# A change to a kernel

A Trainium2 kernel in raw Bass. Each change is traced through the code before it is run; then its result is given, and at the end why.

## The inputs

From the reference program:

~~~python
kernel_name = 'mk_gnn_ffn_d2_gnn_r8_62f190'
~~~

The reference program's inputs, by name, type and shape:

~~~text
x: float32 [6250, 256]
src: int32 [100000]
dst: int32 [100000]
edge_attr_256: float32 [100000, 256]
L0_gnn_W_f: float32 [256, 128]
L0_gnn_a_src_f: float32 [4, 32]
L0_gnn_a_dst_f: float32 [4, 32]
L0_gnn_b_f: float32 [128]
L0_gnn_W_b: float32 [256, 128]
L0_gnn_a_src_b: float32 [4, 32]
L0_gnn_a_dst_b: float32 [4, 32]
L0_gnn_b_b: float32 [128]
L0_gnn_W_fuse: float32 [256, 256]
L0_gnn_b_fuse: float32 [256]
L0_gnn_gamma: float32 [256]
L0_gnn_beta: float32 [256]
L0_gnn_run_mean: float32 [256]
L0_gnn_run_var: float32 [256]
L0_ffn_Wg: float32 [256, 8]
L0_ffn_bg: float32 [8]
L0_ffn_W1: float32 [8, 256, 512]
L0_ffn_b1: float32 [8, 512]
L0_ffn_W2: float32 [8, 512, 256]
L0_ffn_b2: float32 [8, 256]
L1_gnn_Wq: float32 [256, 256]
L1_gnn_bq: float32 [256]
L1_gnn_Wk: float32 [256, 256]
L1_gnn_bk: float32 [256]
L1_gnn_Wv: float32 [256, 256]
L1_gnn_bv: float32 [256]
L1_gnn_We: float32 [256, 256]
L1_gnn_Ws: float32 [256, 256]
L1_gnn_bs: float32 [256]
L1_ffn_W_fx: float32 [256, 512]
L1_ffn_b_fx: float32 [512]
L1_ffn_W_x: float32 [256, 512]
L1_ffn_b_x: float32 [512]
L1_ffn_W_slice: float32 [64, 64]
L1_ffn_b_slice: float32 [64]
L1_ffn_W_q: float32 [64, 64]
L1_ffn_W_k: float32 [64, 64]
L1_ffn_W_v: float32 [64, 64]
L1_ffn_W_out: float32 [512, 256]
L1_ffn_b_out: float32 [256]
L1_ffn_temperature: float32 [1, 8, 1, 1]
~~~

## The kernel

This version passes the check below. Parts that the changes do not touch are left out, as marked.

~~~python
import concourse.bass as bass
from concourse import mybir
from contextlib import ExitStack
FP32 = mybir.dt.float32
BF16 = mybir.dt.bfloat16
I32 = mybir.dt.int32
ALU = mybir.AluOpType
ACT = mybir.ActivationFunctionType
AX = mybir.AxisListType
P = 128
N, D = 6250, 256
E = 100000
NI = -(-N // P)
NG, GT = 7, 7
assert NG * GT == NI
B = 8
T = 784
EP = P * T
NBLK = T // B
LO = 64
KEYS = P * LO
H, C = 8, 32
DEN, MX = H * C, H * C + H
SW = H * C + 2 * H
TW = 136
BIG = 1.0e30
LN_EPS = BN_EPS = 1e-5
EXP = 8
HID = 512
PARTS = (2, 3, 2)
TILES = [0]
# ... lines 32 to 35 left out
class Chip:
# ... lines 37 to 48 left out
    def alone(self, eng):
        eng.sem_inc(self.placed, 1)
# ... lines 51 to 63 left out
def over_groups(eng, prepare, step):
    prepare(0, 0)
    with eng.Fori(0, NG // 2) as i:
        for par in range(2):
            step(i * 2 + par, par, True)
    step(NG - 1, 0, False)
# ... lines 70 to 79 left out
    tt, ts = c.nc.vector.tensor_tensor, c.nc.vector.tensor_scalar
# ... lines 81 to 96 left out
def count_targets(c):
    nc, A = c.nc, c.A
    U = 2
    key, rec = c.key, c.rec
    with ExitStack() as s:
        sb = lambda n, shape, dt=FP32: s.enter_context(nc.sbuf_tensor(n, shape, dt))
# ... lines 103 to 106 left out
        with ExitStack() as s1:
            sb1 = lambda n, shape, dt=FP32: s1.enter_context(nc.sbuf_tensor(n, shape, dt))
            sem = c.semaphores(s1, "h_")
            pb = lambda n: s1.enter_context(nc.psum_tensor(n, [P, 512], FP32))
# ... lines 111 to 114 left out
            junk, tot, offs = sb1("h_junk", [P, P]), sb1("h_tot", [P, 1]), sb1("h_offs", [P, 1])
# ... lines 116 to 124 left out
            xT = sb1("t_xT", [P, 2, 2, GT * P])
            row = sb1("t_row", [P, 2, 2, GT, TW])
            psT = [pb("t_psT0"), pb("t_psT1")]
# ... lines 128 to 134 left out
            vin, root, xr, tr, tc, mm, oc = (sem("t_" + n) for n in ("vin", "root", "xr", "tr", "tc", "mm", "oc"))
# ... lines 136 to 183 left out
            def _(v):
# ... lines 185 to 204 left out
                def count(n):
# ... lines 206 to 232 left out
            def _(act):
# ... lines 234 to 244 left out
                def turned(g):
# ... lines 246 to 263 left out
            def _(pe):
                pe.wait_ge(const_made, 1)
                nc.tensor.matmul(psH[:, 0:LO], c.zrow[:, 0:P], c.zrow[:, 0:LO], start=True, stop=False)
                def count(n):
# ... lines 268 to 351 left out
        def rank_pass(k, rec_out):
            with ExitStack() as s2:
                sb2 = lambda n, shape, dt=FP32: s2.enter_context(nc.sbuf_tensor(f"s{k}_{n}", shape, dt))
                sem = c.semaphores(s2, f"s{k}_")
                pb = lambda n, shape=(P, 512), dt=FP32: s2.enter_context(nc.psum_tensor(f"s{k}_{n}", list(shape), dt))
# ... lines 357 to 362 left out
                rank = sb2("rank", [P, 3, B])
                pos = sb2("pos", [P, U, B], I32)
                row = sb2("row", [P, U, B, 4], I32)
                psT = [pb(f"psT{u}", (P, 1024), BF16) for u in range(U)]
# ... lines 367 to 485 left out
def exchange(c, v, src, dst, k, j):
    tt = c.nc.vector.tensor_tensor
    blocks = SORT_W >> k
    groups = (1 << k) // (2 * j)
    pairs = src[:].rearrange("p (g two j) -> p g two j", two=2, j=j)
# ... lines 491 to 496 left out
        last = tt(large, lo, hi, ALU.max)
    elif j == 1 or groups == 1 or blocks == 2:
        split = lambda a: a.rearrange("p (m d g) j -> p m d g j", d=2, g=groups)
        whole = dst[:]
        turned = lambda at, step: bass.AP(whole.tensor, at, [whole.ap[0]] + [
# ... lines 502 to 504 left out
        last = tt(turned(j, n - j), trim(lo), trim(hi), ALU.max)
# ... lines 506 to 514 left out
        last = exchange(c, v, cur, other, k, 1 << e)
# ... lines 516 to 521 left out
        sb = lambda n, shape, dt=FP32: s.enter_context(nc.sbuf_tensor(f"a0_{n}", shape, dt))
        sem = c.semaphores(s, "a0_")
# ... lines 524 to 554 left out
def graph_passes(c):
    nc, A = c.nc, c.A
    U, G, HH = 2, 16, 4
# ... lines 558 to 561 left out
    with ExitStack() as s:
        sb = lambda n, shape, dt=FP32: s.enter_context(nc.sbuf_tensor(f"g_{n}", shape, dt))
        sem = c.semaphores(s, "g_")
# ... lines 565 to 579 left out
        junk, tot, offs, ends = sb("junk", [P, P]), sb("tot", [P, 1]), sb("offs", [P, 1]), sb("ends", [P, 2, LO], I32)
# ... lines 581 to 647 left out
        def _(pool):
            nc.gpsimd.iota(coli[:], [[1, P]], base=0, channel_multiplier=0)
            nc.gpsimd.iota(rowi[:], [[0, 1]], base=0, channel_multiplier=1).then_inc(places, 1)
            for blk in range(NB):
# ... lines 652 to 665 left out
                for j in range(G):
                    t = (blk % HALF) * G + j
                    at_, tab = (c.rec[:, t, 1:2], c.t1) if blk < HALF else (c.dst_of[:, t:t + 1], c.t2)
# ... lines 669 to 814 left out
        def _(act):
            act.sem_inc(act_st, 1)
            for blk in range(NB):
# ... lines 818 to 822 left out
                nc.scalar.activation(pw[:, :, 0:G], cw[:, 1, :, 1:G1], ACT.Copy).then_inc(pwd, 1)
                nc.scalar.activation(fx.rearrange("p (h k) b -> p h k b", k=C),
                                     cw[:, 0, :, :].unsqueeze(2).to_broadcast([P, HH, C, G1]), ACT.Copy).then_inc(fxd, 1)
# ... lines 826 to 831 left out
                nc.scalar.activation(st[:, u, :, DN:MM].rearrange("p b h -> p h b"), den[:, :, 1:G1],
                                     ACT.Copy).then_inc(act_mt, 1)
                act.wait_ge(std, blk + 1)
                nc.scalar.activation(wv[:, :, 0], wv[:, :, G], ACT.Copy)
                nc.scalar.activation(st[:, u, :, 0:P], wv[:, :, 1:G1].rearrange("p n b -> p b n"),
                                     ACT.Copy).then_inc(act_st, 1)
        @block.tensor
        def _(pe):
# ... lines 840 to 846 left out
            nc.tensor.matmul(spare[0][:, 0:LO], c.zrow[:, 0:P], c.zrow[:, 0:LO], start=False, stop=True).then_inc(hd, 1)
# ... lines 848 to 863 left out
def order_attributes(c):
    nc, A = c.nc, c.A
    U = 2
    with ExitStack() as s:
        sb = lambda n, shape, dt=FP32: s.enter_context(nc.sbuf_tensor("o_" + n, shape, dt))
        sem = c.semaphores(s, "o_")
        idx, rows = sb("idx", [P, U, B, 4], I32), sb("rows", [P, U, B, D])
# ... lines 871 to 874 left out
        def _(pool):
            with pool.If(c.flag_on(pool) > 0):
                with pool.Fori(0, NBLK // U) as i:
                    for u in range(U):
# ... lines 879 to 883 left out
                        for j in range(B):
                            pool.indirect_dma_start(rows[:, u, j, :], None, A["edge_attr_256"],
                                                    bass.IndirectOffsetOnAxis(ap=idx[:, u, j, 2:3], axis=0)).then_inc(got[u], 16)
        @block.sync
        def _(sp):
            with sp.If(c.flag_on(sp) > 0):
                sp.sem_inc(free, U)
                with sp.Fori(0, NBLK // U) as i:
                    for u in range(U):
                        sp.wait_ge(got[u], (i + 1) * (16 * B))
                        sp.dma_start(c.ea_sorted.rearrange("(p t) w -> p (t w)", p=P)[:, bass.ds((i * U + u) * (B * D), B * D)],
                                     rows[:, u, :, :]).then_inc(so[u], 16)
                        sp.wait_ge(so[u], (i + 1) * 16)
                        sp.sem_inc(free, 1)
def edge_pass(c):
    nc, A = c.nc, c.A
    U = 2
    B1 = B + 1
    state = c.state1
    with ExitStack() as s:
# ... lines 904 to 910 stand in the diff
        psT = [pb(f"psT{n}") for n in range(4)]
        psE = s.enter_context(nc.psum_tensor("e1_psE", [P, 4 * 512], FP32))
        parted, parted_next = sb("parted", [P, U, H, B1]), sb("parted_next", [P, U, H, B1])
        kept_h, kept = sb("kept_h", [P, U, H, B1]), sb("kept", [P, U, B])
        at, mt, top, ex, cw, den = (sb(n, [P, H, B1]) for n in ("at", "mt", "top", "ex", "cw", "den"))
        wv, before = sb("wv", [P, B, D]), sb("before", [P, D])
# ... lines 917 to 920 left out
        gq, eg, so = [gq0, gq1], [eg0, eg1], [so0, so1]
        gkv = [[sem(f"gkv{u}{half}") for half in range(2)] for u in range(U)]
        q_used = sem("q_used")
        marked, act_mt = sem("marked"), sem("act_mt")
# ... lines 925 to 927 left out
        def _(sp):
# ... lines 929 to 932 left out
            sp.sem_inc(free, 1)
            unsorted = c.flag_on(sp)
            def load_attributes(b, u):
                at_ = bass.ds(b * (B * D), B * D)
                rows = lambda a: a.rearrange("(p t) w -> p (t w)", t=T)[:, at_]
                with sp.If(unsorted > 0):
                    sp.dma_start(ea[0:112, u, :, :], rows(c.ea_sorted[0:112 * T, :])).then_inc(eg[u], 16)
                    sp.dma_start(ea[112:P, u, :, :], rows(c.ea_sorted[112 * T:EP, :])).then_inc(eg[u], 16)
                with sp.Else():
                    sp.dma_start(ea[0:112, u, :, :], rows(A["edge_attr_256"][0:112 * T, :])).then_inc(eg[u], 16)
                    sp.dma_start(ea[112:P, u, :, :], rows(c.ea_tail)).then_inc(eg[u], 16)
            def store(i, u):
# ... lines 945 to 950 left out
                sp.sem_inc(free, 1)
# ... lines 952 to 963 left out
        def _(pool):
            pairs = c.q.rearrange("(r two) d -> r (two d)", two=2)
            for blk in range(NBLK):
                u = blk % U
                if blk >= U:
                    pool.wait_ge(used, blk - U + 1)
                    c.alone(pool)
                for b in range(B):
                    t = blk * B + b
                    pool.indirect_dma_start(kv[:, u, b, :], None, c.kv, bass.IndirectOffsetOnAxis(
                        ap=c.rec[:, t, 1:2], axis=0)).then_inc(gkv[u][b // 4], 16)
                if blk >= U:
                    pool.wait_ge(q_used, blk - U + 1)
                    c.alone(pool)
# ... lines 978 to 984 stand in the diff
            nc.vector.memset(st[:, :, :, 0:MX], 0.0)
            nc.vector.memset(st[:, :, :, MX:SW], -BIG)
# ... lines 987 to 994 left out
            v.sem_inc(ed, 4)
            with v.Fori(0, NBLK // U) as i:
                for u in range(U):
                    blk = i * U + u
# ... lines 999 to 1007 stand in the diff
                        q4 = q[:, u, 2 * half:2 * half + 2, :].rearrange("p m n -> p (m n)")
                        v4 = kv[:, u, 4 * half:4 * half + 4, D:2 * D]
                        v.wait_ge(ep, blk * 4 + 2 * half + 2)
# ... lines 1011 to 1013 left out
                    v.sem_inc(used, 1)
                    nc.vector.tensor_reduce(at[:, :, 1:B1].rearrange("p h b -> p b h"),
                                            q[:, u, :, :].rearrange("p m (j h k) -> p (m j) h k", j=2, k=C), AX.X,
# ... lines 1017 to 1020 left out
                    by_head = lambda a: a.rearrange("p (h k) -> p h k", k=C)
                    of_head = lambda b: cw[:, :, b].unsqueeze(2).to_broadcast([P, H, C])
# ... lines 1023 to 1026 left out
                    tt(ex[:], at[:], top[:], ALU.subtract).then_inc(exd, 1)
# ... lines 1028 to 1046 left out
            c.alone(v)
# ... lines 1048 to 1050 left out
        def _(act):
            def transposed_attributes(blk):
                for m in range(4):
                    act.wait_ge(tp, blk * 4 + m + 1)
                    nc.scalar.activation(eaT[:, m, :, :, :].rearrange("p a b c -> p (a b c)"), psT[m][:, :],
                                         ACT.Copy).then_inc(tcp, 1)
            def mark_segments(blk, u):
                at_ = bass.ds(blk * B, B)
                to_heads = lambda a: a[:, at_].unsqueeze(1).to_broadcast([P, H, B])
# ... lines 1060 to 1067 stand in the diff
                act.wait_ge(exd, blk + 1)
                nc.scalar.activation(cw[:].rearrange("p h b -> p (h b)"), ex[:].rearrange("p h b -> p (h b)"),
                                     ACT.Exp).then_inc(cwd, 1)
                act.wait_ge(dnd, blk + 1)
                act.wait_ge(free, blk + 1)
                nc.scalar.activation(st[:, u, :, MX:SW].rearrange("p b h -> p h b"), top[:, :, 1:B1], ACT.Copy)
                nc.scalar.activation(st[:, u, :, DEN:MX].rearrange("p b h -> p h b"), den[:, :, 1:B1],
                                     ACT.Copy).then_inc(act_mt, 1)
# ... lines 1076 to 1115 left out
def join_tails(c, layer, other_loads=None):
# ... lines 1117 to 1120 left out
    with ExitStack() as s:
        sb = lambda n, shape, dt=FP32: s.enter_context(nc.sbuf_tensor(f"j{layer}_{n}", shape, dt))
        sem = c.semaphores(s, f"j{layer}_")
        pb = lambda n: s.enter_context(nc.psum_tensor(f"j{layer}_{n}", [P, 512], FP32))
        nxt = sb("nxt", [P, nd], I32)
        last, opened, key, first, before = (sb(n, [P, nd]) for n in ("last", "open", "key", "first", "before"))
        same, pen = sb("same", [P, nd, P]), sb("pen", [P, nd, P])
# ... lines 1128 to 1140 left out
        keyed, found, fetched, counted, weighed, powers, joined, stored = (sem(n) for n in (
# ... lines 1142 to 1154 left out
        def _(pool):
            nc.gpsimd.iota(nth[:], [[0, 1]], base=1, channel_multiplier=1,
                           allow_small_or_imprecise_dtypes=True).then_inc(counted, 1)
            pool.wait_ge(keyed, 1)
            for d in range(nd):
                ends = c.ends[d][1].rearrange("(k a) -> k a", a=1)
                pool.indirect_dma_start(rowof[:, d:d + 1], None, ends,
                                        bass.IndirectOffsetOnAxis(ap=kidx[:, d:d + 1], axis=0)).then_inc(found, 16)
            pool.wait_ge(found, 16 * nd)
            c.alone(pool)
            for d in range(nd):
                pool.indirect_dma_start(row[:, d, :], None, states[d][0:EP + 1, :],
                                        bass.IndirectOffsetOnAxis(ap=rowof[:, d:d + 1], axis=0)).then_inc(fetched, 16)
# ... lines 1168 to 1265 left out
def combine_directions(c):
    nc, A = c.nc, c.A
    HH, ROW = 4, P + 8
    with ExitStack() as s:
        sb = lambda n, shape, dt=FP32: s.enter_context(nc.sbuf_tensor(f"c0_{n}", shape, dt))
        sem = c.semaphores(s, "c0_")
        pb = lambda n: s.enter_context(nc.psum_tensor(f"c0_{n}", [P, 512], FP32))
        endn = sb("endn", [P, 2, NI], I32)
        rows, own = sb("rows", [P, 2, 2, GT, ROW]), sb("own", [P, 2, 2, GT, TW])
# ... lines 1275 to 1280 left out
        psT = [pb("psT0"), pb("psT1")]
        psF = [pb(f"psF{n}") for n in range(GT - 1)]
        ends_in, ld, var_in, var_out, ready, shift, shifted = (sem(n) for n in (
            "ends_in", "ld", "var_in", "var_out", "ready", "shift", "shifted"))
        got, own_in = [sem("got0"), sem("got1")], [sem("own0"), sem("own1")]
        used, xd, fd, catd, tr, tc, mm, fs = (sem(n) for n in ("used", "xd", "fd", "catd", "tr", "tc", "mm", "fs"))
# ... lines 1287 to 1379 left out
            def step(g, par, ahead):
                if ahead:
                    weigh(g + 1, 1 - par)
                fuse(g)
# ... lines 1384 to 1393 left out
            def step(g, par, ahead):
                if ahead:
                    exps(g + 1, 1 - par)
                for j in range(GT):
                    act.wait_ge(tr, g * GT + j + 1)
                    nc.scalar.activation(cT[:, :, j * P:(j + 1) * P],
                                         psT[j % 2][:, 0:2 * P].rearrange("p (k n) -> p k n", k=2), ACT.Copy).then_inc(tc, 1)
# ... lines 1401 to 1410 left out
            def step(g, par, ahead):
                pe.wait_ge(catd, g + 1)
                for j in range(GT):
                    if j >= 2:
                        pe.wait_ge(tc, g * GT + j - 1)
                    for k in range(2):
                        last = nc.tensor.transpose(psT[j % 2][:, k * P:(k + 1) * P], num[:, par, j, k * P:(k + 1) * P], c.ident[:])
                    last.then_inc(tr, 1)
                for j in range(GT):
                    pe.wait_ge(tc, g * GT + j + 1)
                    pe.wait_ge(fs, g * GT + (GT if j == 0 else j + 1 if j < GT - 1 else GT + 1))
                    for k in range(2):
                        last = nc.tensor.matmul(home(j), cT[:, k, j * P:(j + 1) * P], wf[:, k, :],
                                                start=(k == 0), stop=(k == 1))
                    last.then_inc(mm, 1)
# ... lines 1426 to 1448 left out
def experts(c):
    nc, A = c.nc, c.A
    HC = HID // P
    NT, R3 = TILES[-1], 3
    with ExitStack() as s:
        sb = lambda n, shape, dt=FP32: s.enter_context(nc.sbuf_tensor("m_" + n, shape, dt))
        sem = c.semaphores(s, "m_")
        pb = lambda n: s.enter_context(nc.psum_tensor("m_" + n, [P, 512], FP32))
# ... lines 1457 to 1464 left out
        xT = part(3 * D, 2 * D).rearrange("p (u k n) -> p u k n", u=2, k=2)
# ... lines 1466 to 1471 left out
        gate, rank = sb("gate", [P, GT, EXP]), sb("rank", [P, GT, EXP])
# ... lines 1473 to 1483 left out
        which = sb("which", [P, NT])
# ... lines 1485 to 1487 left out
        ld, ldw, lw, vin, root, xr, tr, tc, gd, md, cd, off, ready, rowr = (sem(n) for n in (
# ... lines 1489 to 1491 left out
        sc, fg = [sem(f"sc{r}") for r in range(4)], [sem(f"fg{r}") for r in range(4)]
# ... lines 1493 to 1497 left out
        at_slot = lambda i, k: bass.IndirectOffsetOnAxis(ap=slot[:, i, k:k + 1], axis=0)
# ... lines 1499 to 1561 left out
        def _(v):
            tt, ts, copy = nc.vector.tensor_tensor, nc.vector.tensor_scalar, nc.vector.tensor_copy
            def normalize(g):
# ... lines 1565 to 1574 left out
                if g >= 2:
                    v.wait_ge(tr, (g - 1) * GT)
                v.drain()
                for j in js:
                    ts(xln[:, g % 2, j - g * GT, :], col(j), mv[:, j, 0:1], rstd[:, j:j + 1],
                       ALU.subtract, ALU.mult).then_inc(xr, 1)
            def choose(g):
# ... lines 1582 to 1598 left out
                ts(mask[n][:, :, o:o + GT].rearrange("p e i -> p i e"), rank[:], 1.5, None, ALU.is_lt).then_inc(md, 1)
            def slots(n):
# ... lines 1601 to 1639 left out
            def place(i):
                if i >= 4:
                    v.wait_ge(sc[i % 4], 32 * (i // 4))
                ts(placed[:, i % 4, :], col(i), mv[:, i, 0:1], rstd[:, i:i + 1], ALU.subtract, ALU.mult).then_inc(rowr, 1)
# ... lines 1644 to 1664 left out
            for n in range(1, len(PARTS)):
                slots(n)
            expert = {}
            def turned_rows(t):
                v.wait_ge(xtd, t + 1)
                if t >= 2:
                    v.wait_ge(hd, t - 1)
                copy(xT[:, t % 2, :, :].rearrange("p k n -> p (k n)"), psX[t % 2][:, 0:D]).then_inc(xtc, 1)
            v.wait_ge(ldw, 64 * EXP)
            v.wait_ge(ready, len(PARTS))
            turned_rows(0)
            for t in range(NT + 2):
                if t < NT:
                    expert[t] = v.value_load(table[0:1, t:t + 1], min_val=0, max_val=EXP - 1)
                    v.wait_ge(hd, t + 1)
# ... lines 1680 to 1693 stand in the diff
                    i = first_col[n] + t - TILES[n + 1] - 6
                    if first_col[n] <= i < first_col[n + 1]:
                        finish(i)
            for i in range(first_col[-2], NI):
# ... lines 1698 to 1700 left out
        def _(act):
            for g in range(NG):
# ... lines 1703 to 1706 left out
                for j in range(GT):
                    act.wait_ge(tr, g * GT + j + 1)
                    nc.scalar.activation(xTr[:, g % 2, :, j * P:(j + 1) * P],
                                         psX[j % 2][:, 0:2 * P].rearrange("p (k n) -> p k n", k=2), ACT.Copy).then_inc(tc, 1)
            for t in range(NT + 1):
# ... lines 1712 to 1714 left out
                if t >= 1:
# ... lines 1716 to 1718 left out
                    nc.scalar.activation(hT[:, (t - 1) % 2, :, :].rearrange("p k n -> p (k n)"), psHT[(t - 1) % 2][:, :],
                                         ACT.Copy).then_inc(htc, 1)
        @block.tensor
        def _(pe):
            mm, turn = nc.tensor.matmul, nc.tensor.transpose
            pe.wait_ge(ld, 32)
            def count(n):
# ... lines 1726 to 1728 left out
            for g in range(NG):
                for j in range(GT):
# ... lines 1731 to 1735 left out
                    last.then_inc(tr, 1)
# ... lines 1737 to 1748 left out
            def turn_rows(t):
                pe.wait_ge(lx[t % R3], 16 * (t // R3 + 1))
                if t >= 2:
                    pe.wait_ge(xtc, t - 1)
                for k in range(2):
                    last = turn(psX[t % 2][:, k * P:(k + 1) * P], rows_in[:, t % R3, k * P:(k + 1) * P], c.ident[:])
                last.then_inc(xtd, 1)
# ... lines 1756 to 1758 left out
            turn_rows(0)
            for t in range(NT + 2):
                if t < NT:
# ... lines 1762 to 1765 left out
                    for k in range(2):
                        last = mm(psH[t % 2][:, :], xT[:, t % 2, k, :], w1[:, bass.ds(expert[t] * (2 * HID) + k * HID, HID)],
                                  start=(k == 0), stop=(k == 1))
                    last.then_inc(hd, 1)
                if 1 <= t <= NT:
                    pe.wait_ge(gl, t)
                    if t >= 3:
                        pe.wait_ge(htc, t - 2)
# ... lines 1774 to 1781 stand in the diff
                    if y >= 2:
                        pe.wait_ge(yb, y - 1)
                    for k in range(HC):
# ... lines 1785 to 1790 stand in the diff
        sb = lambda n, shape, dt=FP32: s.enter_context(nc.sbuf_tensor("q_" + n, shape, dt))
        sem = c.semaphores(s, "q_")
        pb = lambda n: s.enter_context(nc.psum_tensor("q_" + n, [P, 512], FP32))
# ... lines 1794 to 1810 stand in the diff
        @block.sync
        def _(sp):
            for n, (wn, bn) in enumerate((("Wq", "bq"), ("Wk", "bk"), ("Wv", "bv"), ("Ws", "bs"))):
                sp.dma_start(wall[:, :, n * D:(n + 1) * D], A["L1_gnn_" + wn].rearrange("(k p) n -> p k n", p=P)).then_inc(ld, 16)
# ... lines 1815 to 1821 stand in the diff
                sp.wait_ge(rows, g + 1)
                sp.dma_start(c.kv.rearrange("(p i) w -> p (i w)", i=NI)[:, bass.ds(g * (2 * GT * D), 2 * GT * D)],
                             kvrow[:, par]).then_inc(st[par], 16)
            over_groups(sp, lambda g, par: None, step)
            sp.wait_ge(st0, 16 * (NG // 2 + 2))
            sp.wait_ge(st1, 16 * (NG // 2 + 1))
            sp.wait_ge(ends_in, 32)
        @block.gpsimd
# ... lines 1830 to 1848 stand in the diff
            nc.vector.memset(zeros[:], 0.0)
            v.wait_ge(starts_in, 16)
            ts(some[:], start[:], EP, None, ALU.is_lt)
            v.drain()
            nc.vector.tensor_tensor_scan(rank[:], some[:], zeros[:], 0.0, ALU.add, ALU.add)
            v.drain()
            nc.vector.tensor_copy(tot[:], rank[:, NI - 1:NI]).then_inc(counted, 1)
            v.drain()
            tt(rank[:], rank[:], some[:], ALU.subtract)
            v.wait_ge(summed, 1)
            nc.vector.tensor_copy(offs[:], psN[:, 0:2])
            v.wait_ge(numbered, 1)
            v.drain()
            ts(rank[:], rank[:], offs[:, 0:1], None, ALU.add)
            ts(ids[:], ids[:], offs[:, 1:2], None, ALU.add)
            v.drain()
            tt(ids[:], ids[:], rank[:], ALU.subtract)
            v.drain()
            tt(rank[:], rank[:], ids[:], ALU.subtract)
            v.drain()
            tt(rank[:], rank[:], some[:], ALU.mult)
# ... lines 1870 to 1877 stand in the diff
            v.drain()
            def prepare(g, par):
                normalize_group(c, v, w, xln, g, vin, root, xr)
            def step(g, par, ahead):
                if ahead:
                    v.wait_ge(tr, (g + 1) * GT)
                    prepare(g + 1, 1 - par)
                v.wait_ge(st[par], turns(g, par, 16))
                v.wait_ge(q_free, g + 1)
# ... lines 1887 to 1912 stand in the diff
            nc.tensor.matmul(psN[:, 0:1], c.triT[:], tot[:], start=True, stop=True)
            nc.tensor.matmul(psN[:, 1:2], c.one[:, 0:1].to_broadcast([P, P]), tot[:], start=True, stop=True).then_inc(summed, 1)
            pe.wait_ge(turned, 1)
            def turn(g, j):
# ... lines 1917 to 1919 left out
                for k in range(2):
                    last = nc.tensor.transpose(psT[j % 2][:, k * P:(k + 1) * P], xln[:, j, k * P:(k + 1) * P], c.ident[:])
                last.then_inc(tr, 1)
            def prepare(g, par):
                for j in range(GT):
                    turn(g, j)
            def step(g, par, ahead):
                pe.wait_ge(tc, (g + 1) * GT)
                for j in range(GT):
                    pe.wait_ge(od, g * GT + j + (1 if j else 2))
                    for n in range(2):
                        for k in range(2):
                            last = nc.tensor.matmul(psO[j % 2][n][:, :], xT[:, par, k, j * P:(j + 1) * P],
                                                    wall[:, k, n * 512:(n + 1) * 512], start=(k == 0), stop=(k == 1))
                    last.then_inc(mm, 1)
                    if ahead and j:
                        turn(g + 1, j - 1)
                if ahead:
                    turn(g + 1, GT - 1)
            pe.sem_inc(od, 2)
            over_groups(pe, prepare, step)
def reload_edges(c):
    nc = c.nc
    with ExitStack() as s:
        sb = lambda n, shape, dt=FP32: s.enter_context(nc.sbuf_tensor("r_" + n, shape, dt))
        sem = c.semaphores(s, "r_")
        opens, zeros, count = (sb(n, [P, T]) for n in ("opens", "zeros", "count"))
        prev, tot, offs = sb("prev", [P, 1], I32), sb("tot", [P, 1]), sb("offs", [P, 1])
        psN = s.enter_context(nc.psum_tensor("r_psN", [P, 512], FP32))
        rl, prev_set, counted, summed = (sem(n) for n in ("ld", "prev_set", "counted", "summed"))
        block = s.enter_context(nc.Block())
        @block.sync
        def _(sp):
            rows = c.rec_d.rearrange("(p t) w -> p t w", p=P)
            sp.dma_start(c.rec[:], rows).then_inc(rl, 16)
            sp.wait_ge(prev_set, 1)
            with nc.allow_non_contiguous_dma("one word of each partition's last record"):
                sp.dma_start(prev[1:P, :], rows[0:P - 1, T - 1, 0:1]).then_inc(rl, 16)
            sp.wait_ge(rl, 32)
        @block.vector
        def _(v):
# ... lines 1961 to 1964 left out
            nc.vector.memset(c.same[:, 0:1], 0.0)
            nc.vector.tensor_tensor(c.same[:, 1:T], k[:, 1:T], k[:, 0:T - 1], ALU.is_equal)
# ... lines 1967 to 1969 left out
            nc.vector.tensor_tensor_scan(count[:], opens[:], zeros[:], 0.0, ALU.add, ALU.add)
            nc.vector.tensor_scalar(c.sep[:], c.same[:], 1.0, BIG, ALU.subtract, ALU.mult)
            v.drain()
            nc.vector.tensor_copy(tot[:], count[:, T - 1:T]).then_inc(counted, 1)
# ... lines 1974 to 1980 stand in the diff
            pe.wait_ge(counted, 1)
            nc.tensor.matmul(psN[:, 0:1], c.triT[:], tot[:], start=True, stop=True).then_inc(summed, 1)
SH, SG, SC = 8, 64, 64
SQ = SH * SG // P
def slice_attention(c):
    nc, A = c.nc, c.A
    ones = D
    XW = D + 1
    with ExitStack() as s:
        sb = lambda n, shape, dt=FP32: s.enter_context(nc.sbuf_tensor("f_" + n, shape, dt))
        sem = c.semaphores(s, "f_")
# ... lines 1992 to 2000 left out
        def loads(sp):
# ... lines 2002 to 2014 left out
            sp.dma_start(endn[:], c.ends[0][1][0:NI * P].rearrange("(p i) -> p i", i=NI)).then_inc(ld, 16)
# ... lines 2016 to 2065 left out
        xln, xT = sb("xln", [P, 2, GT, XW]), sb("xT", [P, 2, GT * P])
        real = sb("real", [P, NI])
        sums = sb("sums", [P, SQ, XW])
        with ExitStack() as s2:
            sb2 = lambda n, shape, dt=FP32: s2.enter_context(nc.sbuf_tensor("f2_" + n, shape, dt))
# ... lines 2071 to 2074 left out
            pb2 = lambda n: s2.enter_context(nc.psum_tensor("f2_" + n, [P, 512], FP32))
            psT = [pb2("psT0"), pb2("psT1")]
            psL = [pb2("psL0"), pb2("psL1")]
            psS = [pb2(f"psS{q}") for q in range(SQ)]
            ri, one, vin, root, xr, tr, tc, lg, lgd, ex, exd, wd, wr, wrc, acc, st, sd = (sem("2" + n) for n in (
# ... lines 2080 to 2086 left out
            def _(sp):
                sp.sem_inc(st[0], 16)
                sp.sem_inc(st[1], 16)
                def step(g, par, ahead):
                    sp.wait_ge(wrc, (g + 1) * GT)
                    sp.dma_start(c.wT[:, bass.ds(g * (SQ * GT * P), SQ * GT * P)], wtT[:, par]).then_inc(st[par], 16)
# ... lines 2093 to 2107 left out
            def _(v):
# ... lines 2109 to 2136 left out
                def prepare(g, par):
                    receive(g, par)
                    normalize_group(c, v, w, xln[:, par], g, vin, root, xr)
                    logits(g, par)
                def step(g, par, ahead):
                    if ahead:
                        receive(g + 1, 1 - par)
                        v.wait_ge(acc, g + 1)
                        normalize_group(c, v, w, xln[:, 1 - par], g + 1, vin, root, xr)
                    v.wait_ge(exd, g + 1)
                    nc.vector.tensor_reduce(dn[:], wt[:, par].rearrange("p i (h g) -> p i h g", g=SG), AX.X, ALU.add)
                    v.drain()
                    nc.vector.reciprocal(dn[:], dn[:])
                    v.drain()
                    tt(dn[:], dn[:], real[:, bass.ds(g * GT, GT)].unsqueeze(2).to_broadcast([P, GT, SH]), ALU.mult)
                    v.drain()
                    tt(hg(wt[:, par]), hg(wt[:, par]), ih(dn[:]), ALU.mult).then_inc(wd, 1)
                    if ahead:
                        logits(g + 1, 1 - par)
# ... lines 2156 to 2161 left out
            def _(act):
# ... lines 2163 to 2165 left out
                def prepare(g, par):
                    root_and_copies(c, act, w, g, vin, root, tr, tc, psT, xT)
                    exps(g, par)
                def step(g, par, ahead):
                    if ahead:
                        root_and_copies(c, act, w, g + 1, vin, root, tr, tc, psT, xT)
                    act.wait_ge(st[par], turns(g, par, 16))
                    for j in range(GT):
                        act.wait_ge(wr, g * GT + j + 1)
                        nc.scalar.activation(wtT[:, par, :, j * P:(j + 1) * P],
                                             psT[j % 2][:, :].rearrange("p (q n) -> p q n", q=SQ), ACT.Copy).then_inc(wrc, 1)
                    if ahead:
                        exps(g + 1, 1 - par)
                over_groups(act, prepare, step)
            @block.tensor
            def _(pe):
# ... lines 2182 to 2187 left out
                def prepare(g, par):
                    transposes(c, pe, xln[:, par], g, xr, tr, tc, psT)
                    for j in range(GT):
                        pe.wait_ge(tc, g * GT + j + 1)
                        pe.wait_ge(lgd, g * GT + j + (1 if j else 2))
                        for k in range(2):
                            last = mm(psL[j % 2][:, :], xT[:, k, j * P:(j + 1) * P], wc[:, k, :], start=(k == 0), stop=(k == 1))
                        last.then_inc(lg, 1)
                def step(g, par, ahead):
                    if ahead:
                        prepare(g + 1, 1 - par)
                    pe.wait_ge(wd, g + 1)
                    for j in range(GT):
                        if j >= 2:
                            pe.wait_ge(wrc, g * GT + j - 1)
                        for q in range(SQ):
                            last = nc.tensor.transpose(psT[j % 2][:, q * P:(q + 1) * P], wt[:, par, j, q * P:(q + 1) * P], c.ident[:])
                        last.then_inc(wr, 1)
                        for q in range(SQ):
                            last = mm(psS[q][:, 0:XW], wt[:, par, j, q * P:(q + 1) * P], xln[:, par, j, :], start=False, stop=False)
                    last.then_inc(acc, 1)
                    pe.wait_ge(wrc, (g + 1) * GT)
# ... lines 2210 to 2214 left out
        with ExitStack() as s3:
# ... lines 2216 to 2287 left out
            def _(v):
# ... lines 2289 to 2313 left out
                tt(at[:], h3(ps[7][0:SG, :]), hsc(mx[:]), ALU.subtract).then_inc(back, 1)
# ... lines 2315 to 2329 left out
        with ExitStack() as s4:
# ... lines 2331 to 2336 left out
            def _(sp):
                full = (P - 1) * NI
                rows = c.out[0:full, :].rearrange("(p i) d -> p (i d)", i=NI)
# ... lines 2340 to 2346 left out
                for g in range(NG):
                    sp.wait_ge(od, (g + 1) * GT)
                    cols = slice(g * GT * D, (g + 1) * GT * D)
                    for p0, p1 in slices_of(0, P - 1):
                        sp.dma_start(rows[p0:p1, cols], c.x[p0:p1, cols]).then_inc(so, 16)
# ... lines 2352 to 2383 left out
def build(nc, A, out):
    c = Chip()
    c.nc, c.A, c.out = nc, A, out
    dram = lambda n, shape, dt=FP32: nc.dram_tensor(n, shape, dt).ap()
    c.t1, c.t2 = dram("t1", (NI * P, TW)), dram("t2", (NI * P, TW))
    c.rec_d, c.key_s, c.first_s = dram("rec_d", (EP, 4), I32), dram("key_s", (EP,), I32), dram("first_s", (P, 1), I32)
    c.ends = [[dram(f"{w}_{k}", (KEYS,), I32) for w in ("start", "end")] for k in ("d", "s")]
    c.st = [dram(n, (EP + KEYS, 4)) for n in ("st_f", "st_b")]
    c.state0, c.state1 = [dram(n, (EP + 1 + P, TW)) for n in ("state_f", "state_b")], dram("state1", (EP + 1 + P, SW))
    c.ea_sorted = dram("ea_sorted", (EP, D))
# ... lines 2394 to 2400 stand in the diff
        c.ident, c.tri, c.triT, c.cols = (sb(n, [P, P]) for n in ("ident", "tri", "triT", "cols"))
        c.identb, c.colsb = sb("identb", [P, P], BF16), sb("colsb", [P, P], BF16)
        c.zrow, c.one = sb("zrow", [P, 2 * D]), sb("one", [P, 1])
        c.tail = sb("tail", [P, SW])
        c.flag, c.lastkey = sb("flag", [P, 1], I32), sb("lastkey", [P, 2], I32)
        c.placed = s.enter_context(nc.semaphore("placed"))
        edges = s.enter_context(ExitStack())
        se = lambda n, shape, dt=FP32: edges.enter_context(nc.sbuf_tensor(n, shape, dt))
        c.key, c.dig, c.places = se("key", [P, 2, T], I32), se("dig", [P, 2, 2, T + B], BF16), se("places", [P, P, B], BF16)
        c.nid, c.rec, c.sep, c.ar = se("nid", [P, LO]), se("rec", [P, T, 4], I32), se("sep", [P, T]), se("ar", [P, T, 4])
        c.dst_of, c.src_of = se("dst_of", [P, T], I32), se("src_of", [P, T], I32)
# ... lines 2412 to 2416 left out
        combine_directions(c)
        experts(c)
        layer1_tables(c)
# ... lines 2420 to 2426 stand in the diff
        edges.close()
        slice_attention(c)
_INS = [
# ... lines 2430 to 2453 left out
~~~

## The check

Each version is built for the chip and then run in the instruction-level simulator with its race detector on. The run must end, and the outputs must be finite and agree with the reference within bounds. A version can fail by a data race, a semaphore race, a deadlock, NaN or inf, wrong values, a read of memory that it has not written, or a refusal by the build. The simulator fills memory that was never written with NaN and refuses most reads of bytes that still belong to an earlier tile.

## Change 1, to the kernel above

~~~diff
--- before.py
+++ after.py
@@ -904,7 +904,6 @@
         sb = lambda n, shape, dt=FP32: s.enter_context(nc.sbuf_tensor(f"e1_{n}", shape, dt))
         sem = c.semaphores(s, "e1_")
         pb = lambda n: s.enter_context(nc.psum_tensor(f"e1_{n}", [P, 512], FP32))
-        alike = sb("alike", [P, U, B], I32)
         kv, q, ea = sb("kv", [P, U, B, 512]), sb("q", [P, U, B // 2, 2 * D]), sb("ea", [P, U, B, D])
         eaT = sb("eaT", [P, 4, 2, 2, P])
         we = sb("we", [P, 2, D])
@@ -978,7 +977,7 @@
                 for m in range(B // 2):
                     t = blk * B + 2 * m
                     pool.indirect_dma_start(q[:, u, m, :], None, pairs, bass.IndirectOffsetOnAxis(
-                        ap=c.q_of[:, t:t + 1], axis=0)).then_inc(gq[u], 16)
+                        ap=c.q_of[:, t // 2:t // 2 + 1], axis=0)).then_inc(gq[u], 16)
         @block.vector
         def _(v):
             tt, copy = nc.vector.tensor_tensor, nc.vector.tensor_copy
@@ -999,9 +998,6 @@
                     v.wait_ge(gq[u], (i + 1) * nrows)
                     v.wait_ge(marked, blk + 1)
                     copy(at[:, :, 0], mt[:, :, B])
-                    for m in range(B // 2):
-                        nc.vector.copy_predicated(q[:, u, m, D:2 * D], alike[:, u, 2 * m + 1:2 * m + 2].to_broadcast([P, D]),
-                                                  q[:, u, m, 0:D])
                     v.drain()
                     for half in range(2):
                         quad = psE[:, half * 1024:(half + 1) * 1024]
@@ -1060,8 +1056,7 @@
                 nc.scalar.activation(parted[:, u, :, 1:B1], to_heads(c.sep), ACT.Copy)
                 nc.scalar.activation(parted_next[:, u, :, 0:B], to_heads(c.sep), ACT.Copy)
                 nc.scalar.activation(kept_h[:, u, :, 1:B1], to_heads(c.same), ACT.Copy)
-                nc.scalar.activation(kept[:, u, :], c.same[:, at_], ACT.Copy)
-                nc.scalar.activation(alike[:, u, :], c.same[:, at_], ACT.Copy).then_inc(marked, 1)
+                nc.scalar.activation(kept[:, u, :], c.same[:, at_], ACT.Copy).then_inc(marked, 1)
             def one_block(blk, u, ahead, later):
                 if ahead:
                     transposed_attributes(blk + 1)
@@ -1680,14 +1675,14 @@
                     if t >= 2:
                         v.wait_ge(htd, t - 1)
                     tt(hid[:, t % 2, :], psH[t % 2][:, :], b1[:, bass.ds(expert[t] * HID, HID)], ALU.add).then_inc(hb, 1)
-                if t + 1 < NT:
-                    turned_rows(t + 1)
                 if t >= 2:
                     y = t - 2
                     v.wait_ge(yd, y + 1)
                     if y >= R3:
                         v.wait_ge(st[y % R3], 16 * (y // R3))
                     tt(rows_out[:, y % R3, :], psY[y % 2][:, 0:D], b2[:, bass.ds(expert[y] * D, D)], ALU.add).then_inc(yb, 1)
+                if t + 1 < NT:
+                    turned_rows(t + 1)
                 if t < NI - first_col[1]:
                     place(first_col[1] + t)
                 for n in range(len(PARTS) - 1):
@@ -1774,8 +1769,6 @@
                     for k in range(HC):
                         last = turn(psHT[(t - 1) % 2][:, k * P:(k + 1) * P], hid[:, (t - 1) % 2, k * P:(k + 1) * P], c.ident[:])
                     last.then_inc(htd, 1)
-                if t + 1 < NT:
-                    turn_rows(t + 1)
                 if t >= 2:
                     y = t - 2
                     pe.wait_ge(htc, y + 1)
@@ -1785,6 +1778,8 @@
                         last = mm(psY[y % 2][:, 0:D], hT[:, y % 2, k, :], w2[:, bass.ds(expert[y] * (HC * D) + k * D, D)],
                                   start=(k == 0), stop=(k == HC - 1))
                     last.then_inc(yd, 1)
+                if t + 1 < NT:
+                    turn_rows(t + 1)
 def layer1_tables(c):
     nc, A = c.nc, c.A
     with ExitStack() as s:
@@ -1794,17 +1789,19 @@
         wall, ball = sb("w", [P, 2, 4 * D]), sb("b", [P, 4 * D])
         w = {"stats": sb("st", [P, GT, 6]), "mv": sb("mv", [P, GT, 2]), "rstd": sb("rs", [P, GT])}
         xln, xT = sb("xln", [P, GT, D]), sb("xT", [P, 2, 2, GT * P])
-        start, slots = sb("start", [P, NI], I32), sb("slots", [P, 2, NI], I32)
+        start, slots = sb("start", [P, NI], I32), sb("slots", [P, 3, NI], I32)
         some, rank, zeros, ids = (sb(n, [P, NI]) for n in ("some", "rank", "zeros", "ids"))
         tot, offs = sb("tot", [P, 1]), sb("offs", [P, 2])
         psN = pb("psN")
         qrow, kvrow, srow = sb("qrow", [P, 2, GT, D]), sb("kvrow", [P, 2, GT, 2 * D]), sb("srow", [P, GT, D])
+        twice = sb("twice", [P, 2, GT, 2, D])
         psT = [pb("psT0"), pb("psT1")]
         psO = [[pb(f"psO{r}{n}") for n in range(2)] for r in range(2)]
         ld, vin, root, xr, tr, tc, mm, od, rows, st0, st1 = (sem(n) for n in (
             "ld", "vin", "root", "xr", "tr", "tc", "mm", "od", "rows", "st0", "st1"))
-        starts_in, counted, summed, slots_made, numbered, q_free, sc0, sc1, ends_in, turned = (sem(n) for n in (
-            "starts_in", "counted", "summed", "slots_made", "numbered", "q_free", "sc0", "sc1", "ends_in", "turned"))
+        starts_in, counted, summed, slots_made, numbered, twice_free, sc0, sc1, ends_in, turned = (sem(n) for n in (
+            "starts_in", "counted", "summed", "slots_made", "numbered", "twice_free", "sc0", "sc1", "ends_in", "turned"))
+        q_biased, q_copied, q_free = sem("q_biased"), sem("q_copied"), sem("q_free")
         sc = [sc0, sc1]
         st = [st0, st1]
         block = s.enter_context(nc.Block())
@@ -1815,7 +1812,7 @@
                 sp.dma_start(ball[:, n * D:(n + 1) * D], row_bcast(A["L1_gnn_" + bn], 0, D)).then_inc(ld, 16)
             sp.dma_start(start[:], c.ends[0][0][0:NI * P].rearrange("(p i) -> p i", i=NI)).then_inc(starts_in, 16)
             sp.dma_start(c.q[0:1, :], c.zrow[0:1, 0:D]).then_inc(ends_in, 16)
-            sp.dma_start(c.q[2 * NI * P + 1:2 * NI * P + 2, :], c.zrow[0:1, 0:D]).then_inc(ends_in, 16)
+            sp.dma_start(c.q[4 * NI * P + 1:4 * NI * P + 2, :], c.zrow[0:1, 0:D]).then_inc(ends_in, 16)
             sp.sem_inc(st0, 16)
             sp.sem_inc(st1, 16)
             def step(g, par, ahead):
@@ -1830,19 +1827,23 @@
         def _(pool):
             nc.gpsimd.iota(ids[:], [[1, NI]], base=0, channel_multiplier=NI,
                            allow_small_or_imprecise_dtypes=True).then_inc(numbered, 1)
-            pool.sem_inc(q_free, 2)
+            pairs = c.q.rearrange("(r two) d -> r (two d)", two=2)
+            at_slot = lambda n, i: bass.IndirectOffsetOnAxis(ap=slots[:, n, i:i + 1], axis=0)
+            pool.sem_inc(twice_free, 2)
             pool.wait_ge(slots_made, 1)
             for g in range(NG):
-                pool.wait_ge(rows, g + 1)
-                c.alone(pool)
                 for j in range(GT):
-                    for n in range(2):
-                        pool.indirect_dma_start(c.q, bass.IndirectOffsetOnAxis(ap=slots[:, n, g * GT + j:g * GT + j + 1], axis=0),
-                                                qrow[:, g % 2, j, :], None).then_inc(sc[g % 2], 16)
+                    pool.wait_ge(q_copied, g * GT + j + 1)
+                    c.alone(pool)
+                    i = g * GT + j
+                    pool.indirect_dma_start(pairs, at_slot(0, i), twice[:, g % 2, j, :, :].rearrange("p r d -> p (r d)"),
+                                            None).then_inc(sc[g % 2], 16)
+                    for n in range(1, 3):
+                        pool.indirect_dma_start(c.q, at_slot(n, i), twice[:, g % 2, j, 0, :], None).then_inc(sc[g % 2], 16)
                 if g:
-                    pool.wait_ge(sc[1 - g % 2], 2 * GT * 16 * ((g - 1) // 2 + 1))
-                    pool.sem_inc(q_free, 1)
-            pool.wait_ge(sc[(NG - 1) % 2], 2 * GT * 16 * ((NG - 1) // 2 + 1))
+                    pool.wait_ge(sc[1 - g % 2], 3 * GT * 16 * ((g - 1) // 2 + 1))
+                    pool.sem_inc(twice_free, 1)
+            pool.wait_ge(sc[(NG - 1) % 2], 3 * GT * 16 * ((NG - 1) // 2 + 1))
         @block.vector
         def _(v):
             tt, ts = nc.vector.tensor_tensor, nc.vector.tensor_scalar
@@ -1870,8 +1871,9 @@
             v.drain()
             tt(rank[:], rank[:], ids[:], ALU.add)
             v.drain()
-            ts(slots[:, 0, :], rank[:], 2.0, 2.0, ALU.mult, ALU.add)
-            ts(slots[:, 1, :], rank[:], 2.0, 1.0, ALU.mult, ALU.add).then_inc(slots_made, 1)
+            ts(slots[:, 0, :], rank[:], 2.0, 1.0, ALU.mult, ALU.add)
+            ts(slots[:, 1, :], rank[:], 4.0, 4.0, ALU.mult, ALU.add)
+            ts(slots[:, 2, :], rank[:], 4.0, 1.0, ALU.mult, ALU.add).then_inc(slots_made, 1)
             v.wait_ge(ld, 128)
             tt(wall[:, :, 2 * D:3 * D], wall[:, :, 2 * D:3 * D], wall[:, :, D:2 * D], ALU.subtract)
             tt(ball[:, 2 * D:3 * D], ball[:, 2 * D:3 * D], ball[:, D:2 * D], ALU.subtract).then_inc(turned, 1)
@@ -1887,26 +1889,44 @@
                 for j in range(GT):
                     v.wait_ge(mm, g * GT + j + 1)
                     o = psO[j % 2]
-                    tt(qrow[:, par, j, :], o[0][:, 0:D], ball[:, 0:D], ALU.add)
+                    tt(qrow[:, par, j, :], o[0][:, 0:D], ball[:, 0:D], ALU.add).then_inc(q_biased, 1)
                     tt(kvrow[:, par, j, 0:D], o[0][:, D:2 * D], ball[:, D:2 * D], ALU.add)
                     tt(kvrow[:, par, j, D:2 * D], o[1][:, 0:D], ball[:, 2 * D:3 * D], ALU.add)
                     tt(srow[:, j, :], o[1][:, D:2 * D], ball[:, 3 * D:4 * D], ALU.add).then_inc(od, 1)
                 v.drain()
-                nc.vector.tensor_scalar(qrow[:, par], qrow[:, par], float(C) ** -0.5, None, ALU.mult).then_inc(rows, 1)
+                v.sem_inc(rows, 1)
                 xg = c.x[:, bass.ds(g * (GT * D), GT * D)]
                 tt(xg, xg, srow[:].rearrange("p i d -> p (i d)"), ALU.add)
                 v.drain()
             over_groups(v, prepare, step)
         @block.scalar
         def _(act):
-            def root_of(g, par):
+            def root_of(g):
                 act.wait_ge(vin, g + 1)
                 nc.scalar.activation(w["rstd"][:], w["rstd"][:], ACT.Sqrt).then_inc(root, 1)
+            def turned_rows(g, par, j):
+                act.wait_ge(tr, g * GT + j + 1)
+                nc.scalar.activation(xT[:, par, :, j * P:(j + 1) * P],
+                                     psT[j % 2][:, 0:2 * P].rearrange("p (k n) -> p k n", k=2), ACT.Copy).then_inc(tc, 1)
+            def prepare(g, par):
+                root_of(g)
                 for j in range(GT):
-                    act.wait_ge(tr, g * GT + j + 1)
-                    nc.scalar.activation(xT[:, par, :, j * P:(j + 1) * P],
-                                         psT[j % 2][:, 0:2 * P].rearrange("p (k n) -> p k n", k=2), ACT.Copy).then_inc(tc, 1)
-            over_groups(act, root_of, lambda g, par, ahead: root_of(g + 1, 1 - par) if ahead else None)
+                    turned_rows(g, par, j)
+            def step(g, par, ahead):
+                if ahead:
+                    root_of(g + 1)
+                act.wait_ge(twice_free, g + 1)
+                for j in range(GT):
+                    if ahead:
+                        turned_rows(g + 1, 1 - par, j)
+                    act.wait_ge(q_biased, g * GT + j + 1)
+                    last = nc.scalar.activation(twice[:, par, j, :, :], qrow[:, par, j, :].unsqueeze(1).to_broadcast([P, 2, D]),
+                                                ACT.Copy, scale=float(C) ** -0.5)
+                    last.then_inc(q_copied, 1)
+                act.wait_ge(q_copied, (g + 1) * GT)
+                act.sem_inc(q_free, 1)
+            act.sem_inc(q_free, 2)
+            over_groups(act, prepare, step)
         @block.tensor
         def _(pe):
             pe.wait_ge(counted, 1)
@@ -1974,7 +1994,9 @@
             v.wait_ge(summed, 1)
             nc.vector.tensor_copy(offs[:], psN[:, 0:1])
             v.drain()
-            nc.vector.tensor_scalar(c.q_of[:], count[:], offs[:, 0:1], None, ALU.add)
+            nc.vector.tensor_scalar(count[:], count[:], offs[:, 0:1], 2.0, ALU.add, ALU.mult)
+            v.drain()
+            nc.vector.tensor_tensor(c.q_of[:], count[:, 0:T:2], c.same[:, 1:T:2], ALU.subtract)
             v.drain()
         @block.tensor
         def _(pe):
@@ -2394,7 +2416,7 @@
     c.ea_tail = dram("ea_tail", (16 * T, D))
     c.wT = dram("wT", (P, SQ * NI * P))
     c.xs, c.ys = ([dram(f"{w}{n}", ((TILES[n + 1] - TILES[n]) * P, D)) for n in range(len(PARTS))] for w in ("xs", "ys"))
-    c.kv, c.q = dram("kv", (NI * P, 512)), dram("q", (2 * NI * P + 2, D))
+    c.kv, c.q = dram("kv", (NI * P, 512)), dram("q", (4 * NI * P + 2, D))
     with ExitStack() as s:
         sb = lambda n, shape, dt=FP32: s.enter_context(nc.sbuf_tensor(n, shape, dt))
         c.x = sb("x", [P, NI * D])
@@ -2420,7 +2442,7 @@
         edges = s.enter_context(ExitStack())
         se = lambda n, shape, dt=FP32: edges.enter_context(nc.sbuf_tensor(n, shape, dt))
         c.rec, c.sep, c.same = se("rec1", [P, T, 4], I32), se("sep1", [P, T]), se("same1", [P, T])
-        c.q_of = se("q_of", [P, T], I32)
+        c.q_of = se("q_of", [P, T // 2], I32)
         reload_edges(c)
         order_attributes(c)
         edge_pass(c)
~~~

### Trace

1. The diff in order.
 - edge_pass: `alike` [P,2,8] I32 is gone, the q gather index becomes `c.q_of[:, t // 2:t // 2 + 1]`, the `copy_predicated` loop is gone, and `marked` moves to the `kept` copy.
 - experts: on Vector and on PE the work for tile t+1 (`turned_rows`/`turn_rows`: psX, xT, xtd, xtc) moves behind that of tile t-2 (psY, yd, yb).
 - layer1_tables: `slots` gets three rows, and `twice` [P,2,7,2,256] and semaphores `twice_free`, `q_biased`, `q_copied` are new. The last zero row moves. The pool scatters three times per column. `rows` becomes a `sem_inc`. Scalar scales, duplicates and signals `q_free`.
 - reload_edges: `q_of` becomes 2·count − same on 392 columns.
 - build: `c.q` has 4·NI·P+2 rows, and `q_of` has T//2 columns.

2. Layout of `c.q`. NI·P = 6272, so there are 25090 rows, an even number, and `(r two)` gives 12545 pairs. For rank r, slot 0 = 2r+1 in pairs covers rows 4r+2 and 4r+3. Slots 1 and 2 are rows 4r+4 and 4r+1.
 - r=0 writes rows 1..4; r=3136 writes 12545..12548; r=6271 writes 25085..25088.
 - Row 0 and row 25089 = 4·6272+1 are the zero rows.
 - Does rank cover every value? The visible arithmetic numbers nodes with edges first and puts the rest at id + total − rank, a permutation. No row is left unwritten or written twice, and none is out of bounds.

3. Meaning of a pair. A segment numbered c = r+1 gives 2c − same. With same=1 at the odd edge this is 2r+1, rows 4r+2/4r+3: q of r twice. With same=0 it is 2r+2, rows 4r+4 and 4(r+1)+1: q of r, then of r+1. The removed predicated copy replaced the second half by the first exactly when `alike` at 2m+1 was one, so the values match. The largest c = 6272 gives pair 12544, rows 25088/25089, both written.

4. Are the slices of `q_of` consistent? `count[:, 0:T:2]` and `c.same[:, 1:T:2]` each have 392 columns, as does `q_of`. Edge t=8·blk+2m is even, so t//2 is its column: blk 0 uses 0..3, blk 49 uses 196..199, blk 97 uses 388..391. The forced `c.same[:, 0:1]` zero is in an even column and is never subtracted. The in-place write of `count` waits on `summed`, which follows `counted`, so `tot` has been copied. A drain separates it from the subtraction. The integers stay far below 2^24.

5. Removed `alike`. `marked` now sits on the last ACTIVATE of `mark_segments`. The Scalar queue is strict FIFO by the Trainium skill's PSUM page. Vector still waits `marked` and `gq[u]` before `v.drain()`. Other uses of `alike` would lie in omitted lines; none is printed.

6. Experts. Could the new order cycle? PE iteration t now runs mm(t), turn hid(t-1), y(t-2), turn_rows(t+1). Vector runs hb(t), yb(t-2), turned_rows(t+1).
 - t=0 and 1: no y work; PE transposes rows 1 and 2, and Vector copies them.
 - t=2: PE's y=0 waits `htc` 1, from hid(0), turned in iteration 1. Vector waits `yd` 1, now issued before turn_rows(3), then waits `xtd` 4.
 - t=10: PE waits `yb` 7, given in Vector iteration 8, and turn_rows(11) waits `xtc` 10, from Vector iteration 8. Vector's turned_rows(11) waits `hd` 10, so xT[1] is free.
 - t=NT and NT+1: neither side turns rows.
 No cycle appears. The bank guards are unchanged: psX by xtc, psY by yb. The sync and scalar loops there are partly omitted; nothing printed relies on yd implying xtd.

7. `twice_free`. Pool adds 2, then one in each iteration g≥1 after the scatters of g-1. Scalar step g waits g+1: g=0,1 pass at once; g=2 needs 3, given after `sc[0]` reaches 3·7·16 = 336; g=6 needs 7 = 2+5, given in pool iteration 5 after group 4's scatters. The awaited values 336, 672, 1008 and 1344 on `sc[0]` match the numbers issued for groups 0, 2, 4, 6. No half of `twice` is overwritten while read.

8. `q_biased` and `q_copied`. Vector's add into qrow carries `q_biased`; Scalar waits 7g+j+1, then copies [P,1,256] broadcast to [P,2,256] with scale. Pool waits `q_copied` 7g+j+1, calls `c.alone`, then issues three DMAs with sources of 512, 256 and 256 elements. Scalar waits for its own (g+1)·7 before `sem_inc(q_free, 1)`, so the sequencer increment cannot run ahead of the reads. Vector step g waits `q_free` g+1: step 2 needs step 0 of Scalar finished, the right half. Every semaphore has one incrementing engine.

9. Can PE, Scalar and Vector lock over the interleaving? In step g, PE runs matmul 0 and 1 needing od 7g+2 (previous group finished), then turn(g+1,0). Scalar j=0 waits that transpose, then `q_biased` 7g+1, from matmul 0. PE's turn(g+1,2) comes after matmul 3 and of Scalar needs only turned row 0. Scalar j=6 needs turn(g+1,6), issued after all matmuls; by then Scalar requires only q tiles up to 5. Vector's prepare(g+1) wants `root` g+2, and Scalar executes `root_of(g+1)` before its `twice_free` wait. The last group has no ahead work. The chain always moves forward.

10. `v.sem_inc(rows, 1)` replaces an increment on an instruction. Could kvrow be stored early? The skill's PSUM page warns that a sequencer increment is no completion signal, and names drain as what waits for an idle engine. `v.drain()` stands directly before it and follows all kvrow writes. Sync is the only printed waiter on `rows` left, and it reads kvrow, whose reuse is guarded by `st[par]`.

11. Space. `twice` adds 2·7·2·256·4 = 28672 B and slots 196 B. The block totals about 114 KB: w 8192, ball 4096, xln 7168, xT 14336, qrow 14336, kvrow 28672, srow 7168, twice 28672 and small ones. With c.x at 50176 B and some 6 KB of visible constants, that is about 171 KB against about 208 KiB. PSUM stays at 7 banks. All new operands are SBUF for Scalar and DMA, which is legal.

12. Weighing. The riskiest new access is the plain `sem_inc` on `rows` ahead of the kvrow store, closed by the `v.drain()` before it. Next are the twice buffers, closed by `twice_free` and the sc counts. The remaining doubt is in omitted expert loops. The forecast is that the version passes.

Verdict before the run: it passes the check (chance of passing: 84 in 100).

### Result

The version passed the check. It also gave the right result on a Trainium2 chip.

## Why change 1 passed

A near version failed with a data race:

~~~text
RaceCondition: Single-core race (core 0)
WRITE(e1_wv) without proper synchronization with prior op READ(e1_wv) which is DVE instruction #3667, but this WRITE is only synchronized with DVE instructions through #3666.
Prior Instruction I-33216 : DVE TensorScalarPtr out=[dt.float32@e1_st_set+1904:[[4352, 128], [1, 256]]] in=[dt.float32@e1_st_set+1632:[[4352, 128], [1, 256]], dt.float32@e1_kept_set+7:[[16, 128], [1, 1]], dt.float32@e1_wv_set+1792:[[2048, 128], [1, 256]]] op0=AluOpType.mult reverse0=False op1=AluOpType.add reverse1=False apply_transpose=False is_tensor_scalar_addr=False is_scalar_tensor_tensor=True is_tensor_tensor_scan=False negate_second_output=False  update:S[e1_std]++1
[cut]
~~~

From that version to this one:

~~~diff
--- before.py
+++ after.py
@@ -999,4 +999,5 @@
                     v.wait_ge(marked, blk + 1)
                     copy(at[:, :, 0], mt[:, :, B])
+                    v.drain()
                     for half in range(2):
                         quad = psE[:, half * 1024:(half + 1) * 1024]
~~~

The easiest place to break was the block boundary in `edge_pass`. The change deletes the `copy_predicated` loop that stood between `copy(at[:, :, 0], mt[:, :, B])` and `for half in range(2):`, but keeps the `v.drain()` behind it. `wv` is a single buffer, `sb("wv", [P, B, D])`, with no `U` half, so each block rewrites what the last one read.

The near version differs only by lacking that drain. Its message names the prior reader, I-33216: a multiply-add on `e1_wv_set+1792`, row 7 at 256 elements a row, writing `e1_st_set+1904`, row 7 at 272, with `update:S[e1_std]++1`. That is the last edge of a block with `u` = 0. The unordered WRITE is not identified; it is likely a write of the next block into `wv`, in left-out lines of the half loop. It was synchronized only through #3666, one short of #3667, so the waits that stayed did not cover this reader.

The deciding rule follows from the message and the one-line repair: an overwrite such as this one of `wv`, even on the same Vector queue, needs a drain or a wait that covers the last reader. The Trainium skill's VectorE page reports unsafe same-engine read-after-write only; it measures no case of this write-after-read.

In `layer1_tables`, `twice_free` guards the halves of `twice`, and `v.drain()` precedes `v.sem_inc(rows, 1)`.

The trace in hindsight. The forecast was right. Steps 2 to 4 and 7 to 10 carried it: pair layout, buffer handshakes and the interleaving, whose recounts hold. The result settles the doubts over rank coverage and the partly left-out expert loops.

Step 8 is false in "Every semaphore has one incrementing engine": `od` is raised by two, through `pe.sem_inc(od, 2)` and Vector's `.then_inc(od, 1)` on the `srow` add.

Step 5 reached the kept `v.drain()` in `edge_pass` but never asked what it orders once the loop before it is gone. Step 12 ranked the plain `sem_inc` on `rows` as the riskiest point; the near version's run shows the `edge_pass` drain guarding `wv`. Steps 2, 6 and 9 rested partly on left-out lines.

To carry over. When Vector work is deleted next to a `v.drain()`, check whether that drain also separates the previous block's last reads of a single-buffered tile from this block's first writes.
